# A change to a kernel

A Trainium2 kernel in raw Bass. Each change is traced through the code before it is run; then its result is given, and at the end why.

## The inputs

From the reference program:

~~~python
kernel_name = 'mk_decoder_postln_d1_seqx_r4_8e2ea2'
~~~

The reference program's inputs, by name, type and shape:

~~~text
x: float32 [32, 256, 256]
ctx_1024: float32 [32, 77, 256]
L0_attn_w_qkv: float32 [256, 768]
L0_attn_b_qkv: float32 [768]
L0_attn_w_proj: float32 [256, 256]
L0_attn_b_proj: float32 [256]
L0_xattn_w_q: float32 [256, 1024]
L0_xattn_w_k: float32 [256, 1024]
L0_xattn_w_v: float32 [256, 1024]
L0_xattn_w_o: float32 [1024, 256]
L0_ffn_k0: bool [512, 1024]
L0_ffn_k1: bool [1024, 1024]
L0_ffn_k2: bool [1024, 256]
L0_ffn_s0: float32 []
L0_ffn_s1: float32 []
L0_ffn_s2: float32 []
~~~

## The kernel

This version passes the check below. Parts that the changes do not touch are left out, as marked.

~~~python
from contextlib import ExitStack
import concourse.bass as bass
from concourse import mybir
F32 = mybir.dt.float32
F32R = mybir.dt.float32r
F16 = mybir.dt.float16
BF16 = mybir.dt.bfloat16
U8 = mybir.dt.uint8
ALU = mybir.AluOpType
ACT = mybir.ActivationFunctionType
AX_X = mybir.AxisListType.X
P = 128
# ... lines 13 to 15 left out
def nth(i, per, k):
    return i * per + k
def decoder_layer(nc, x, ctx, w_qkv, b_qkv, w_proj, b_proj, w_q, w_k, w_v, w_o, k0, k1, k2, s0, s1, s2, out):
    B, S, D = x.shape
    SK = ctx.shape[1]
    H = 16
    HD = D // H
    XD = w_q.shape[1] // H
    F = k1.shape[0]
    KD = D // P
    TB = S // P
    NP = H // 2
    KX = w_q.shape[1] // P
    KF = F // P
# ... lines 30 to 32 left out
    ROW_M = 3 * HD
    KST = ROW_M + 1
    NQ = D // HD // 2
    with ExitStack() as stack:
        def sb(name, shape, dt):
            return stack.enter_context(nc.sbuf_tensor(name, shape, dt))
        def sem(name):
            return stack.enter_context(nc.semaphore(name))
        wqkv_h = sb("wqkv_h", [P, KD, 3 * D], F32R)
        wqkv_l = sb("wqkv_l", [P, KD, 3 * D], F32R)
# ... lines 43 to 46 left out
        wk = sb("wk", [P, KD, H * XD], F32)
        wv = sb("wv", [P, KD, H * XD], F32)
        wo_h = sb("wo_h", [P, KX, D], F32R)
        wo_l = sb("wo_l", [P, KX, D], F32R)
        w0 = sb("w0", [P, KD, F], F16)
        w1 = sb("w1", [P, KF, F], F16)
# ... lines 53 to 56 left out
        ident = sb("ident", [P, P], F32)
# ... lines 58 to 65 left out
        x_in = sb("x_in", [P, TB, D], F32)
        xb = sb("xb", [P, TB, D], F32)
        xt_h = sb("xt_h", [P, KD, S], F32R)
        xt_l = sb("xt_l", [P, KD, S], F32R)
        low = sb("low", [P, KX, S], F32R)
        q2_l = low
        high = sb("high", [P, KX, S], F32R)
# ... lines 73 to 79 left out
        qk_h = probs_flat[:, 0:4 * S].bitcast(F32R).rearrange("p (m t) -> p m t", m=4)
        qk_l = probs_flat[:, 4 * S:8 * S].bitcast(F32R).rearrange("p (m t) -> p m t", m=4)
        o_h = sb("o_h", [P, KD, S], F32R)
        o_l = sb("o_l", [P, KD, S], F32R)
        x1 = sb("x1", [P, TB, D], F32)
        c_in = sb("c_in", [SK, D], F32)
        ct = sb("ct", [P, KD, SK + 1], F32)
# ... lines 87 to 90 left out
        o_raw = o2[:, 0:4, :]
# ... lines 92 to 94 left out
        x2 = sb("x2", [P, TB, D], F32)
        x2t_h = sb("x2t_h", [P, KD, S], F16)
        x2t_l = sb("x2t_l", [P, KD, S], F16)
        r0_h = sb("r0_h", [P, KF, S], F16)
        r0_l = sb("r0_l", [P, KF, S], F16)
        r1_h = sb("r1_h", [P, KF, S], F16)
        r1_l = sb("r1_l", [P, KF, S], F16)
# ... lines 102 to 104 left out
        row_max2 = sb("row_max2", [P, TB, P], F32)
        inv_s = row_max2[:].rearrange("p b h -> p (b h)")
        head_rows = sb("head_rows", [P, S], F32R)
        neg_max = head_rows[0:H, :]
        neg_max2 = head_rows
        inv_h = head_rows
        stats = sb("stats", [P, 3, TB, 6], F32)
        mv = sb("mv", [P, 3, TB, 2], F32)
        var_eps = sb("var_eps", [P, 3, TB], F32)
        rstd = sb("rstd", [P, 3, TB], F32)
        ps = stack.enter_context(nc.psum_tensor("ps", [P, 8, 512], F32))
        w_in = [sem(f"w_in{n}") for n in range(4)]
        wkv_in = sem("wkv_in")
        kb_in = sem("kb_in")
        small_in = sem("small_in")
        x_loaded = sem("x_loaded")
        c_loaded = sem("c_loaded")
# ... lines 122 to 128 stand in the diff
        w_high = sem("w_high")
        w_low = sem("w_low")
        w_bin = sem("w_bin")
        coef = sem("coef")
        pe_xt, pe_qk, pe_v, pe_x2t, pe_ct, pe_k2, pe_v2 = (sem("pe_" + n) for n in "xt qk v x2t ct k2 v2".split())
        pe_sq, pe_mt, pe_st, pe_pv, pe_pj, pe_x1t = (sem("pe_" + n) for n in "sq mt st pv pj x1t".split())
        pe_q2, pe_sq2, pe_mt2, pe_st2, pe_pv2, pe_iv, pe_wo = (
            sem("pe_" + n) for n in "q2 sq2 mt2 st2 pv2 iv wo".split())
        pe_z0, pe_z1, pe_z2 = (sem("pe_" + n) for n in "z0 z1 z2".split())
        a_xt, a_qk, a_x2t, a_ct, a_k2, a_v2, a_nm, a_p, a_o, a_oh, a_x1t, a_q2, a_nm2, a_p2, a_o2, a_ih, a_o2h, a_r0, a_r1 = (
            sem("a_" + n) for n in "xt qk x2t ct k2 v2 nm p o oh x1t q2 nm2 p2 o2 ih o2h r0 r1".split())
        d_xt, d_qk, d_v, d_x2t, d_k2, d_v2, d_mx, d_rc, d_on, d_ol, d_y1, d_x1, d_x1t, d_q2, d_mx2, d_is, d_il = (
            sem("d_" + n) for n in "xt qk v x2t k2 v2 mx rc on ol y1 x1 x1t q2 mx2 is il".split())
        d_o2, d_o2l, d_y2, d_x2, d_r0, d_r1, d_y3, d_out = (
            sem("d_" + n) for n in "o2 o2l y2 x2 r0 r1 y3 out".split())
        d_bn = [sem(f"d_bn{n}") for n in range(3)]
        d_ag = [sem(f"d_ag{n}") for n in range(3)]
        g_xb, g_p = sem("g_xb"), sem("g_p")
        passed_dve, passed_pool = sem("passed_dve"), sem("passed_pool")
        g_ve = [sem(f"g_ve{n}") for n in range(3)]
        g_rs = [sem(f"g_rs{n}") for n in range(3)]
# ... lines 150 to 152 left out
        def column_pieces(n, stage, dst):
            if n:
                return [(stage, dst[:])]
            pieces = [(stage[:, :, 2 * D:], dst[:, :, 2 * D:])]
            for kk in range(KD):
                for m in range(2 * KD):
                    src = stage[:, kk, (m // 2) * D:(m // 2 + 1) * D].rearrange("p (n e d) -> p e d n", e=2, d=HD)
# ... lines 160 to 167 stand in the diff
        kb1 = probs[:].rearrange("p a b -> p (a b)").bitcast(U8).rearrange("p (k n) -> p k n", k=KF)
        o2_flat = o2[:].rearrange("p a b -> p (a b)")
        stage_qkv = o2_flat[:, 0:KD * 3 * D].rearrange("p (k n) -> p k n", k=KD)
        stage_p = o2_flat[:, KD * 3 * D:].rearrange("p (k n) -> p k n", k=KD)
        stage_q = o2_flat.rearrange("p (k n) -> p k n", k=KD)
        stage_o = probs_flat.rearrange("p (k n) -> p k n", k=KX)
        split = ((stage_qkv, wqkv_h, wqkv_l), (stage_p, wp_h, wp_l), (stage_q, wq_h, wq_l), (stage_o, wo_h, wo_l))
        @block.sync
        def _(sp):
            sp.dma_start(x_in[:], x[0].rearrange("(b p) d -> p b d", p=P)).then_inc(x_loaded, 16)
            sp.dma_start(c_in[:], ctx[0]).then_inc(c_loaded, 16)
            sp.dma_start(stage_qkv, w_qkv.rearrange("(k p) n -> p k n", p=P)).then_inc(w_in[0], 16)
            sp.dma_start(stage_p, w_proj.rearrange("(k p) n -> p k n", p=P)).then_inc(w_in[1], 16)
            for m in range(2 * KD):
                src = b_qkv[(m // 2) * D:(m // 2 + 1) * D].rearrange("(p e d) -> e d p", e=2, d=HD)[m % 2]
                sp.dma_start(bias_qk[:, m:m + 1], src, allow_slow_non_contiguous=True).then_inc(small_in, 16)
            for b in range(TB):
                sp.dma_start(bias_v[:, b, :], b_qkv[2 * D:3 * D].partition_broadcast(P)).then_inc(small_in, 16)
# ... lines 186 to 191 left out
            sp.dma_start(wk[:], w_k.rearrange("(k p) n -> p k n", p=P)).then_inc(wkv_in, 16)
# ... lines 193 to 198 left out
            def load(j):
                sp.wait_ge(pe_xt, nth(j, 1, 0))
                sp.wait_ge(g_xb, nth(j, 1, 0))
                sp.wait_ge(pe_ct, nth(j, 1, 0))
                sp.dma_start(x_in[:], x_rows[bass.ds(j * S, S), :].rearrange("(b p) d -> p b d", p=P))\
                  .then_inc(x_loaded, 16)
                sp.dma_start(c_in[:], ctx_rows[bass.ds(j * SK, SK), :]).then_inc(c_loaded, 16)
            def head_stacks(j):
                sp.wait_ge(a_qk, nth(j, 4, 4))
                sp.dma_start(qk_d[0], qk_h.bitcast(F32)).then_inc(qk_saved, 16)
                sp.wait_ge(d_qk, nth(j, 4, 4))
                sp.dma_start(qk_d[1], qk_l.bitcast(F32)).then_inc(qk_saved, 16)
                sp.wait_ge(qk_saved, nth(j, 32, 32))
                for dst, at, both, one, done in ((q_st, 0, HD, 0, q_stacked), (k_st, KD, 0, 2 * HD, k_stacked)):
                    for e in range(2):
                        src = qk_d[:, :, at + e, :].rearrange("a (d p) t -> (a d) p t", p=NP)
                        r = 64 * e + both
                        sp.dma_start(dst[r:r + 2 * HD, :, :].bitcast(F32), src).then_inc(done, 16)
                        r = 64 * e + one
                        sp.dma_start(dst[r:r + HD, :, :].bitcast(F32), src[0:HD]).then_inc(done, 16)
            def attention(i, first, f, more=True):
                if more:
                    load(i + 1)
                sp.wait_ge(a_nm, nth(i, 1, 1))
                sp.wait_ge(q_stacked, nth(i, 64, 64))
                for e in range(2):
                    sp.dma_start(q_st[64 * e + ROW_M:64 * e + ROW_M + 1, :, :].bitcast(F32),
# ... lines 226 to 236 stand in the diff
                    head_stacks(i + 1)
            def store(f):
                sp.wait_ge(d_out, nth(f, 2, 2))
# ... lines 240 to 243 left out
            with sp.Fori(1, B - 1) as i:
                attention(i, False, i - 1)
            attention(B - 1, False, B - 2, more=False)
            store(B - 1)
            sp.wait_ge(stored, 16 * B)
        @block.gpsimd
        def _(pool):
            pool.memset(ident[:], 0.0).then_inc(const_pool, 1)
# ... lines 252 to 260 left out
            pool.affine_select(out=head_row[:], in_=head_row[:], compare_op=ALU.is_equal, fill=0.0, base=0,
                               pattern=[[-1, 4], [-32, 4], [0, SK + 1]], channel_multiplier=1).then_inc(const_pool, 1)
# ... lines 263 to 270 left out
            def biased(j):
                pool.wait_ge(x_loaded, nth(j, 16, 16))
                pool.tensor_tensor(xb[:], x_in[:], bias_p[:], ALU.add).then_inc(g_xb, 1)
            def attention(i, first, f, more=True):
                for n in range(NP):
                    pool.wait_ge(a_p, nth(i, NP, n + 1))
# ... lines 277 to 286 left out
            def inverse_deviation(n, i):
                pool.wait_ge(d_ag[n], nth(i, 2, 2))
                pool.sem_inc(passed_pool, 1)
                pool.tensor_scalar(var_eps[:, n, :], mv[:, n, :, 1], EPS, None, ALU.add).then_inc(g_ve[n], 1)
# ... lines 291 to 294 left out
            with pool.Fori(1, B - 1) as i:
                attention(i, False, i - 1)
            attention(B - 1, False, B - 2, more=False)
            inverse_deviation(2, B - 1)
        @block.scalar
        def _(act):
            for n, (stage, high_part, _) in enumerate(split):
                act.wait_ge(w_in[n], 16)
                pieces = column_pieces(n, stage, high_part)
                for src, dst in pieces:
# ... lines 305 to 341 stand in the diff
                        act.wait_ge(pe_pv, nth(i, NP, n - 1))
                    b = 4 + 2 * (n % 2)
                    act.activation(pr[:, n % 2, :, :], ps[:, b:b + 2, P:512], ACT.Exp, scale=SELF_SCALE)\
                       .then_inc(a_p, 1)
                    if n in (5, NP - 1):
                        m = n // 6
                        act.wait_ge(pe_pv, nth(i, NP, 4 * m + 4))
                        act.activation(o_raw[:, 2 * m:2 * m + 2, :], ps[:, 2 + m, :], ACT.Copy).then_inc(a_o, 1)
# ... lines 350 to 362 stand in the diff
                act.wait_ge(pe_mt2, nth(i, 1, 1))
                act.activation(neg_max2[:], ps[:, 2, 0:S], ACT.Copy, scale=-1.0).then_inc(a_nm2, 1)
                if more:
                    transposed_x(i + 1)
                for u in range(5):
                    if u < 4:
                        for e in range(2):
                            act.wait_ge(pe_st2, nth(i, 8, 2 * u + e + 1))
                            if u >= 2:
# ... lines 372 to 382 stand in the diff
                    queries_keys(i + 1, 1)
                for u in range(4):
                    act.wait_ge(d_o2, nth(i, 4, u + 1))
                    act.activation(high[:, 2 * u:2 * u + 2, :], o2[:, 2 * u:2 * u + 2, :], ACT.Copy)\
                       .then_inc(a_o2h, 1)
            def transposed_x2(f):
                act.wait_ge(pe_x2t, nth(f, 1, 1))
                act.activation(x2t_h[:], ps[:, 3, :], ACT.Copy).then_inc(a_x2t, 1)
            transposed_x(0)
            queries_keys(0, 0)
            queries_keys(0, 1)
            attention(0, True, None)
            with act.Fori(1, B - 1) as i:
                attention(i, False, i - 1)
# ... lines 397 to 405 stand in the diff
            dve.memset(v[:], 1.0).then_inc(const_dve, 1)
            dve.memset(kbd_h[:].bitcast(F32), 0.0).then_inc(const_dve, 1)
            dve.memset(row_max2[:], 0.0).then_inc(const_dve, 1)
# ... lines 409 to 431 left out
            dve.tensor_tensor(w0[:], kb0[:, 0:KD, :], kb0[:, KD:2 * KD, :], ALU.subtract).then_inc(w_bin, 1)
            dve.tensor_scalar(w1[:], kb1, ffn_coef[:, 1:2], ffn_coef[:, 2:3], ALU.mult, ALU.add).then_inc(w_bin, 1)
            dve.tensor_scalar(w2[:], kb2, 2.0, -1.0, ALU.mult, ALU.add).then_inc(w_bin, 1)
            dve.wait_ge(w_bin, 1)
            dve.tensor_scalar(w0[:], w0[:], ffn_coef[:, 0:1], None, ALU.mult).then_inc(w_bin, 1)
# ... lines 437 to 441 left out
            def layer_norm_stats(n, y, i):
                for b in range(TB):
                    dve.bn_stats(stats[:, n, b, :], y[:, b, :]).then_inc(d_bn[n], 1)
                for b in range(TB):
                    dve.wait_ge(d_bn[n], nth(i, 2, b + 1))
                    dve.sem_inc(passed_dve, 1)
                    dve.bn_aggr(mv[:, n, b, :], stats[:, n, b, :]).then_inc(d_ag[n], 1)
            def layer_norm_apply(n, dst, y, done, i):
                dve.wait_ge(g_rs[n], nth(i, 1, 1))
# ... lines 451 to 459 stand in the diff
                bank = 4 + h % 4
                for b, keys in enumerate((slice(0, P), slice(S, 2 * S))):
                    k = 2 * h + b
                    width = (b + 1) * P
                    if not (isinstance(i, int) and i == 0 and k < 4):
                        dve.wait_ge(d_mx, nth(i, 2 * H, k - 3))
                    dve.sem_inc(passed_dve, 1)
                    dve.tensor_tensor_reduce(out=junk[:, h % 2, b * P:b * P + width], in0=ps[:, bank, keys],
                                             in1=causal[:, b * P:b * P + width], scale=1.0, scalar=LOWEST,
                                             op0=ALU.add, op1=ALU.max, accum_out=row_max[:, b, h:h + 1])\
                       .then_inc(d_mx, 1)
            def transposed_x(j):
                dve.wait_ge(a_xt, nth(j, 1, 1))
                dve.tensor_tensor(xt_l[:].rearrange("p a b -> p (a b)"), ps[:, 3, :],
# ... lines 474 to 489 stand in the diff
            def self_output_low(i, m):
                dve.wait_ge(a_oh, nth(i, 2, m + 1))
                dve.tensor_tensor(o_l[:, m, :], o_c[:, m, :], o_h[:, m, :].bitcast(F32), ALU.subtract).then_inc(d_ol, 1)
            def attention(i, first, f, first_f=False, more=True):
                for n in range(2):
                    for e in range(2):
# ... lines 496 to 521 stand in the diff
                dve.tensor_copy(v2[:, 512:1024], ps[0:SK, 7, :]).then_inc(d_v2, 1)
                dve.wait_ge(pe_pj, nth(i, 1, 1))
                dve.tensor_tensor(x1[:].rearrange("p a b -> p (a b)"), ps[:, 4, :],
                                  xb[:].rearrange("p a b -> p (a b)"), ALU.add).then_inc(d_y1, 1)
                dve.wait_ge(d_y1, nth(i, 1, 1))
# ... lines 527 to 533 stand in the diff
                        dve.wait_ge(a_q2, nth(i, 4, u + 1))
                        dve.tensor_tensor(q2_l[:, 2 * u:2 * u + 2, :].rearrange("p a b -> p (a b)"), ps[:, 6 + u % 2, :],
                                          q2_h[:, 2 * u:2 * u + 2, :].rearrange("p a b -> p (a b)").bitcast(F32),
                                          ALU.subtract).then_inc(d_q2, 1)
                    if u >= 1:
                        for t in (2 * u - 2, 2 * u - 1):
                            dve.wait_ge(pe_sq2, nth(i, KX, t + 1))
                            at = 64 * (t % 2) + t // 2
                            dve.tensor_reduce(row_max2[:, :, at:at + 33:32],
                                              ps[:, 4 + t % 2, :].rearrange("p (b e k) -> p b e k", b=2, e=2)[:, :, :, 0:SK],
                                              AX_X, ALU.max).then_inc(d_mx2, 1)
                if more:
                    transposed_x(i + 1)
                if not first:
                    ffn_sum(f, first_f)
# ... lines 549 to 553 left out
                if more:
                    queries_keys(i + 1, 0)
                    queries_keys(i + 1, 1)
                for u in range(5):
# ... lines 558 to 562 left out
                    if u < 2 and more:
                        queries_keys(i + 1, u + 2)
                    if u >= 1:
                        dve.wait_ge(a_o2h, nth(i, 4, u))
                        dve.tensor_tensor(low[:, 2 * u - 2:2 * u, :], o2[:, 2 * u - 2:2 * u, :],
                                          high[:, 2 * u - 2:2 * u, :].bitcast(F32), ALU.subtract).then_inc(d_o2l, 1)
# ... lines 569 to 576 stand in the diff
            def transposed_x2(f):
                dve.wait_ge(a_x2t, nth(f, 1, 1))
                dve.tensor_tensor(x2t_l[:].rearrange("p a b -> p (a b)"), ps[:, 3, :],
                                  x2t_h[:].rearrange("p a b -> p (a b)"), ALU.subtract).then_inc(d_x2t, 1)
            def ffn_sum(f, first_f):
                if not first_f:
                    dve.wait_ge(stored, nth(f, 16, 0))
                for b in range(TB):
                    dve.wait_ge(pe_z2, nth(f, 2, b + 1))
                    dve.scalar_tensor_tensor(y3[:, b, :], ps[:, b, 0:D], ffn_coef[:, 3:4], x2[:, b, :],
                                             ALU.mult, ALU.add).then_inc(d_y3, 1)
                dve.wait_ge(d_y3, nth(f, 2, 2))
# ... lines 589 to 592 left out
            for m in range(4):
                queries_keys(0, m)
            self_values(0)
            attention(0, True, None)
            attention(1, False, 0, first_f=True)
            with dve.Fori(2, B - 1) as i:
                attention(i, False, i - 1)
# ... lines 600 to 608 stand in the diff
        def _(pe):
            pe.wait_ge(const_pool, 14)
# ... lines 611 to 614 left out
            def transposes(src, bank, i, done):
                for kk in range(KD):
                    for b in range(TB):
# ... lines 618 to 626 stand in the diff
            def tokens_by_weights(dst, a_h, a_l, b, w_h, w_l, cols, blocks):
                rows = slice(b * P, (b + 1) * P)
                for kk in range(blocks):
                    for n, (a, w) in enumerate(((a_h, w_h), (a_l, w_h), (a_h, w_l))):
# ... lines 631 to 662 stand in the diff
                    pe.wait_ge(d_r1, nth(f, 4, 4))
                rows = slice(b * P, (b + 1) * P)
                for kk in range(KF):
                    pe.matmul(ps[:, b, 0:D], r1_h[:, kk, rows], w2[:, kk, :], start=kk == 0, stop=False)
                    last = pe.matmul(ps[:, b, 0:D], r1_l[:, kk, rows], w2[:, kk, :], start=False, stop=kk == KF - 1)
                last.then_inc(pe_z2, 1)
            def transposed_x2(f):
                pe.wait_ge(d_x2, nth(f, 2, 2))
                transposes(x2, 3, f, pe_x2t)
            def scores_by_query(i, h):
                if h >= 4:
                    pe.wait_ge(d_mx, nth(i, 2 * H, 2 * (h - 3)))
                rows = slice(64 * (h % 2), 64 * (h % 2) + ROW_M)
                for b in range(TB):
                    last = pe.matmul(ps[:, 4 + h % 4, b * S:(b + 1) * S], q_st[rows, h // 2, b * P:(b + 1) * P],
                                     k_st[rows, h // 2, :], start=True, stop=True)
                last.then_inc(pe_sq, 1)
            def scores_by_key(i, n):
                if n >= 2:
                    pe.wait_ge(a_p, nth(i, NP, n - 1))
                for e in range(2):
                    rows = slice(64 * e, 64 * e + KST)
# ... lines 685 to 688 left out
            def values(i, n):
                pe.wait_ge(g_p, nth(i, NP, n + 1))
                for e in range(2):
# ... lines 692 to 694 left out
                    rows = slice(32 * j, 32 * j + 32)
# ... lines 696 to 700 left out
            def cross_scores_by_query(i, t):
                if t >= 2:
                    pe.wait_ge(d_mx2, nth(i, KX, t - 1))
# ... lines 704 to 707 left out
            def cross_scores_by_key(i, u):
                if u >= 2:
                    pe.wait_ge(a_p2, nth(i, 8, 2 * u - 2))
                for e in range(2):
                    rows = slice(64 * e, 64 * e + 64)
                    for t in (2 * u, 2 * u + 1):
                        dst = ps[0:SK, 4 + 2 * (u % 2) + e, (t % 2) * S:(t % 2 + 1) * S]
                        pe.matmul(dst, kbd_h[:, t, e, 0:SK], q2_h[:, t, :], start=True, stop=False)
                        pe.matmul(dst, kbd_h[:, t, e, 0:SK], q2_l[:, t, :], start=False, stop=False)
                        pe.matmul(dst, k2_l[rows, t, 0:SK], q2_h[rows, t, :], start=False, stop=False)
                        last = pe.matmul(dst, head_row[:, t // 2, 2 * (t % 2) + e, 0:SK], neg_max2[:],
                                         start=False, stop=True)
                    last.then_inc(pe_st2, 1)
            def cross_values(i, u):
# ... lines 722 to 724 left out
                for t in (2 * u, 2 * u + 1):
                    for e in range(2):
                        p = probs[0:SK, 2 * (u % 2) + e, (t % 2) * S:(t % 2 + 1) * S]
                        pe.matmul(ps[64 * e:64 * e + 64, 2, (t % 2) * S:(t % 2 + 1) * S],
                                  v2[:, (2 * t + e) * XD:(2 * t + e + 1) * XD], p, start=True, stop=True)
                for t in (2 * u, 2 * u + 1):
                    for e in range(2):
                        p = probs[0:SK, 2 * (u % 2) + e, (t % 2) * S:(t % 2 + 1) * S]
                        j = (2 * t + e) % 4
# ... lines 734 to 750 stand in the diff
                if u >= 2:
                    pe.wait_ge(d_o2, nth(i, 4, u - 1))
                for t in (2 * u, 2 * u + 1):
                    dst = ps[:, 2 + u % 2, (t % 2) * S:(t % 2 + 1) * S]
                    seam = (2 * t + 1) * (SK + 1)
                    pair = head_row[:].rearrange("p u j k -> p (u j k)")[:, seam - XD:seam + XD]
# ... lines 757 to 804 stand in the diff
                                         start=kk == 0, stop=kk == KD - 1)
                    last.then_inc(pe_v2, 1)
                pe.wait_ge(a_oh, nth(i, 2, 2))
                pe.wait_ge(d_ol, nth(i, 2, 2))
                for b in range(TB):
                    last = tokens_by_weights(ps[:, 4, b * D:(b + 1) * D], o_h, o_l, b, wp_h, wp_l, slice(0, D), KD)
# ... lines 811 to 821 stand in the diff
                    if u < 4:
                        if u >= 2:
# ... lines 824 to 853 stand in the diff
                spread_inverse(i, 0)
                spread_inverse(i, 1)
                if more:
# ... lines 857 to 875 stand in the diff
            with pe.Fori(2, B - 1) as i:
                attention(i, False, i - 1)
# ... lines 878 to 886 stand in the diff
        "L0_xattn_w_k", "L0_xattn_w_v", "L0_xattn_w_o", "L0_ffn_k0", "L0_ffn_k1", "L0_ffn_k2", "L0_ffn_s0",
        "L0_ffn_s1", "L0_ffn_s2"]
def kernel(**inputs):
# ... lines 890 to 895 left out
    for name in _INS:
        a = _np.ascontiguousarray(inputs[name])
        arrays[f"in_{name}"] = a
        args.append(nc.dram_tensor(f"in_{name}", a.shape, _mybir.dt.from_np(a.dtype), kind="ExternalInput").ap())
    shape = tuple(inputs["x"].shape)
    args.append(nc.dram_tensor("out_0", shape, _mybir.dt.float32, kind="ExternalOutput").ap())
# ... lines 902 to 904 left out
~~~

## The check

Each version is built for the chip and then run in the instruction-level simulator with its race detector on. The run must end, and the outputs must be finite and agree with the reference within bounds. A version can fail by a data race, a semaphore race, a deadlock, NaN or inf, wrong values, a read of memory that it has not written, or a refusal by the build. The simulator fills memory that was never written with NaN and refuses most reads of bytes that still belong to an earlier tile. The race detector takes semaphore waits and drains, with what follows from them, as order. Queue order serves between TensorE's matmuls and transposes, except in the row-tile case below; on another engine it does not order a compute instruction's write after an earlier compute instruction's read, whatever the distance. It also counts as data races, when nothing orders them, two engines on one PSUM bank and 32-partition quadrant, reads included; two matmuls from different row tiles of one tiling mode into one bank and quadrant; and two Pool instructions in which different Q7 cores both read or both write the same 16 partitions, the cores being counted from each operand's start partition. A wait on an engine's compute instruction covers its earlier compute instructions. Most reads of SBUF or PSUM bytes last written under another tensor's name are refused, padding included.

## Change 1, to the kernel above

~~~diff
--- before.py
+++ after.py
@@ -122,7 +122,7 @@
         q_stacked = sem("q_stacked")
         k_stacked = sem("k_stacked")
         max_stacked = sem("max_stacked")
-        o_packed = sem("o_packed")
+        o_packed = [sem(f"o_packed{m}") for m in range(KD)]
         stored = sem("stored")
         const_pool = sem("const_pool")
         const_dve = sem("const_dve")
@@ -160,8 +160,7 @@
                     pieces.append((src[:, m % 2], dst[:, kk, m * P:(m + 1) * P].rearrange("p (d n) -> p d n", n=NP)))
             return pieces
         qk_d = nc.dram_tensor("qk_scratch", [2, P, 2 * KD, S], F32, kind="Internal").ap()
-        o_d = nc.dram_tensor("o_scratch", [KD, 2, P, S], F32, kind="Internal").ap()
-        qk_saved, o_saved = sem("qk_saved"), sem("o_saved")
+        qk_saved = sem("qk_saved")
         block = stack.enter_context(nc.Block())
         kb0 = r0_h[:].rearrange("p a b -> p (a b)").bitcast(U8).rearrange("p (k n) -> p k n", k=2 * KD)
         kb2 = r0_l[:].rearrange("p a b -> p (a b)").bitcast(U8)[:, 0:KF * D].rearrange("p (k n) -> p k n", k=KF)
@@ -226,11 +225,10 @@
                                  neg_max[e::2, :].bitcast(F32)).then_inc(max_stacked, 16)
                 for m in range(KD):
                     sp.wait_ge(a_o, nth(i, 2, m + 1))
-                    sp.dma_start(o_d[m].rearrange("e p t -> p e t"), o_raw[:, 2 * m:2 * m + 2, :]).then_inc(o_saved, 16)
-                    sp.wait_ge(o_saved, nth(i, 32, 16 * m + 16))
-                    rows = o_d[m].rearrange("e (r two) t -> two (e r) t", two=2)
                     for part, dst in ((1, s_c), (0, o_c)):
-                        sp.dma_start(dst[:, m, :], rows[part]).then_inc(o_packed, 16)
+                        for e in range(2):
+                            sp.dma_start(dst[64 * e:64 * e + 64, m, :], o_raw[part::2, 2 * m + e, :])\
+                              .then_inc(o_packed[m], 16)
                 if not first:
                     store(f)
                 if more:
@@ -305,37 +303,37 @@
                     last = act.activation(dst, src, ACT.Copy)
                 last.then_inc(w_high, 1)
             act.wait_ge(small_in, 16 * 11)
-            def relu(z, r_h, pe_z, done, low_done, f, u):
+            def relu(bank, r_h, pe_z, done, f, u):
                 act.wait_ge(pe_z, nth(f, 4, u + 1))
-                act.activation(r_h[:, 2 * u:2 * u + 2, :], ps[:, u % 2, :], ACT.Relu).then_inc(done, 1)
+                act.activation(r_h[:, 2 * u:2 * u + 2, :], ps[:, bank, :], ACT.Relu).then_inc(done, 1)
             def transposed_x(j):
                 act.wait_ge(pe_xt, nth(j, 1, 1))
                 act.activation(xt_h[:], ps[:, 3, :], ACT.Copy).then_inc(a_xt, 1)
+                act.wait_ge(pe_ct, nth(j, 1, 1))
+                act.activation(ct[:, :, 0:SK], ps[:, 7, 0:2 * P].rearrange("p (k t) -> p k t", k=2)[:, :, 0:SK],
+                               ACT.Copy).then_inc(a_ct, 1)
             def queries_keys(j, u):
                 act.wait_ge(pe_qk, nth(j, 2, u + 1))
                 for m in (2 * u, 2 * u + 1):
-                    act.activation(qk_h[:, m, :], ps[:, 6 + u, (m % 2) * S:(m % 2 + 1) * S], ACT.Identity,
+                    act.activation(qk_h[:, m, :], ps[:, 4 + u, (m % 2) * S:(m % 2 + 1) * S], ACT.Identity,
                                    bias=bias_qk[:, m:m + 1]).then_inc(a_qk, 1)
             def attention(i, first, f, more=True):
-                act.wait_ge(pe_ct, nth(i, 1, 1))
-                act.activation(ct[:, :, 0:SK], ps[:, 2, 0:2 * P].rearrange("p (k t) -> p k t", k=2)[:, :, 0:SK],
-                               ACT.Copy).then_inc(a_ct, 1)
                 for n in range(2):
                     act.wait_ge(pe_k2, nth(i, 2, n + 1))
-                    src = ps[:, 6 + n, :].rearrange("p (m t) -> p m t", m=4)
+                    src = ps[:, 4 + n, :].rearrange("p (m t) -> p m t", m=4)
                     for e in range(2):
                         act.activation(kbd_h[64 * e:64 * e + 64, 4 * n:4 * n + 4, e, 0:SK],
                                        src[64 * e:64 * e + 64, :, 0:SK], ACT.Copy).then_inc(a_k2, 1)
                 if not first:
                     transposed_x2(f)
                     for u in range(4):
-                        relu(ps, r0_h, pe_z0, a_r0, d_r0, f, u)
-                    relu(ps, r1_h, pe_z1, a_r1, d_r1, f, 0)
-                    relu(ps, r1_h, pe_z1, a_r1, d_r1, f, 1)
+                        relu(u, r0_h, pe_z0, a_r0, f, u)
+                    relu(0, r1_h, pe_z1, a_r1, f, 0)
+                    relu(1, r1_h, pe_z1, a_r1, f, 1)
                 act.wait_ge(pe_mt, nth(i, 1, 1))
                 act.activation(neg_max[:], ps[0:H, 2, 0:S], ACT.Copy, scale=-1.0).then_inc(a_nm, 1)
                 if not first:
-                    relu(ps, r1_h, pe_z1, a_r1, d_r1, f, 2)
+                    relu(0, r1_h, pe_z1, a_r1, f, 2)
                 for n in range(NP):
                     act.wait_ge(pe_st, nth(i, NP, n + 1))
                     if n >= 2:
@@ -350,13 +348,13 @@
                 act.wait_ge(d_on, nth(i, 2, 1))
                 act.activation(o_h[:, 0, :], o_c[:, 0, :], ACT.Copy).then_inc(a_oh, 1)
                 if not first:
-                    relu(ps, r1_h, pe_z1, a_r1, d_r1, f, 3)
+                    relu(1, r1_h, pe_z1, a_r1, f, 3)
                 act.wait_ge(pe_v2, nth(i, 2, 1))
                 act.activation(v2[:, 0:512], ps[0:SK, 5, :], ACT.Copy).then_inc(a_v2, 1)
                 act.wait_ge(d_on, nth(i, 2, 2))
                 act.activation(o_h[:, 1, :], o_c[:, 1, :], ACT.Copy).then_inc(a_oh, 1)
                 act.wait_ge(pe_x1t, nth(i, 1, 1))
-                act.activation(xt_h[:], ps[:, 6, :], ACT.Copy).then_inc(a_x1t, 1)
+                act.activation(xt_h[:], ps[:, 3, :], ACT.Copy).then_inc(a_x1t, 1)
                 for u in range(4):
                     act.wait_ge(pe_q2, nth(i, 4, u + 1))
                     act.activation(q2_h[:, 2 * u:2 * u + 2, :], ps[:, 6 + u % 2, :], ACT.Copy).then_inc(a_q2, 1)
@@ -372,11 +370,11 @@
                                 act.wait_ge(pe_pv2, nth(i, 4, u - 1))
                             act.activation(probs[0:SK, 2 * (u % 2) + e, :], ps[0:SK, 4 + 2 * (u % 2) + e, :],
                                            ACT.Exp, scale=CROSS_SCALE).then_inc(a_p2, 1)
+                    if u == 4 and more:
+                        queries_keys(i + 1, 0)
                     if u >= 1:
                         act.wait_ge(pe_pv2, nth(i, 4, u))
                         act.activation(o2[:, 2 * u - 2:2 * u, :], ps[:, 2, :], ACT.Copy).then_inc(a_o2, 1)
-                if more:
-                    queries_keys(i + 1, 0)
                 act.wait_ge(d_is, nth(i, 1, 1))
                 act.activation(inv_h[:], inv_s, ACT.Copy).then_inc(a_ih, 1)
                 if more:
@@ -397,9 +395,9 @@
             attention(B - 1, False, B - 2, more=False)
             transposed_x2(B - 1)
             for u in range(4):
-                relu(ps, r0_h, pe_z0, a_r0, d_r0, B - 1, u)
+                relu(u, r0_h, pe_z0, a_r0, B - 1, u)
             for u in range(4):
-                relu(ps, r1_h, pe_z1, a_r1, d_r1, B - 1, u)
+                relu(u % 2, r1_h, pe_z1, a_r1, B - 1, u)
         @block.vector
         def _(dve):
             dve.memset(k_st[:].bitcast(F32), 1.0).then_inc(const_dve, 1)
@@ -451,9 +449,9 @@
                 for b in range(TB):
                     dve.tensor_scalar(dst[:, b, :], y[:, b, :], mv[:, n, b, 0:1], rstd[:, n, b:b + 1],
                                       ALU.subtract, ALU.mult).then_inc(done, 1)
-            def relu_low(r_h, r_l, high_done, done, f, u):
+            def relu_low(bank, r_h, r_l, high_done, done, f, u):
                 dve.wait_ge(high_done, nth(f, 4, u + 1))
-                dve.scalar_tensor_tensor(r_l[:, 2 * u:2 * u + 2, :], ps[:, u % 2, :].rearrange("p (a t) -> p a t", a=2),
+                dve.scalar_tensor_tensor(r_l[:, 2 * u:2 * u + 2, :], ps[:, bank, :].rearrange("p (a t) -> p a t", a=2),
                                          0.0, r_h[:, 2 * u:2 * u + 2, :], ALU.max, ALU.subtract).then_inc(done, 1)
             def self_max(i, h):
                 dve.wait_ge(pe_sq, nth(i, H, h + 1))
@@ -474,16 +472,16 @@
                                   xt_h[:].rearrange("p a b -> p (a b)").bitcast(F32), ALU.subtract).then_inc(d_xt, 1)
             def queries_keys(j, m):
                 dve.wait_ge(a_qk, nth(j, 4, 2 * (m // 2) + 2))
-                dve.scalar_tensor_tensor(qk_l[:, m, :], ps[:, 6 + m // 2, (m % 2) * S:(m % 2 + 1) * S],
+                dve.scalar_tensor_tensor(qk_l[:, m, :], ps[:, 4 + m // 2, (m % 2) * S:(m % 2 + 1) * S],
                                          bias_qk[:, m:m + 1], qk_h[:, m, :].bitcast(F32),
                                          ALU.add, ALU.subtract).then_inc(d_qk, 1)
             def self_values(j):
                 dve.wait_ge(pe_v, nth(j, 1, 1))
                 dve.tensor_tensor(v[:, :, :, 0::2].rearrange("p b h d -> p (b h) d"),
-                                  ps[:, 5, :].rearrange("p (m d) -> p m d", d=HD),
+                                  ps[:, 6, :].rearrange("p (m d) -> p m d", d=HD),
                                   bias_v[:].rearrange("p b (h d) -> p (b h) d", d=HD), ALU.add).then_inc(d_v, 1)
             def self_output(i, m):
-                dve.wait_ge(o_packed, nth(i, 64, 32 * m + 32))
+                dve.wait_ge(o_packed[m], nth(i, 64, 64))
                 dve.reciprocal(s_c[:, m, :], s_c[:, m, :]).then_inc(d_rc, 1)
                 dve.wait_ge(d_rc, nth(i, 2, m + 1))
                 dve.tensor_tensor(o_c[:, m, :], o_c[:, m, :], s_c[:, m, :], ALU.mult).then_inc(d_on, 1)
@@ -496,26 +494,26 @@
                         dve.wait_ge(a_k2, nth(i, 4, 2 * n + e + 1))
                         rows = slice(64 * e, 64 * e + 64)
                         dve.tensor_tensor(k2_l[rows, 4 * n:4 * n + 4, 0:SK],
-                                          ps[:, 6 + n, :].rearrange("p (m t) -> p m t", m=4)[rows, :, 0:SK],
+                                          ps[:, 4 + n, :].rearrange("p (m t) -> p m t", m=4)[rows, :, 0:SK],
                                           kbd_h[rows, 4 * n:4 * n + 4, e, 0:SK].bitcast(F32), ALU.subtract)\
                            .then_inc(d_k2, 1)
                 if not first:
                     transposed_x2(f)
                     for u in range(4):
-                        relu_low(r0_h, r0_l, a_r0, d_r0, f, u)
+                        relu_low(u, r0_h, r0_l, a_r0, d_r0, f, u)
                 for h in range(10):
                     self_max(i, h)
                 if not first:
-                    relu_low(r1_h, r1_l, a_r1, d_r1, f, 0)
+                    relu_low(0, r1_h, r1_l, a_r1, d_r1, f, 0)
                 for h in range(10, H):
                     self_max(i, h)
                 if not first:
-                    relu_low(r1_h, r1_l, a_r1, d_r1, f, 1)
-                    relu_low(r1_h, r1_l, a_r1, d_r1, f, 2)
+                    relu_low(1, r1_h, r1_l, a_r1, d_r1, f, 1)
+                    relu_low(0, r1_h, r1_l, a_r1, d_r1, f, 2)
                 self_output(i, 0)
                 self_output_low(i, 0)
                 if not first:
-                    relu_low(r1_h, r1_l, a_r1, d_r1, f, 3)
+                    relu_low(1, r1_h, r1_l, a_r1, d_r1, f, 3)
                 self_output(i, 1)
                 self_output_low(i, 1)
                 dve.wait_ge(pe_v2, nth(i, 2, 2))
@@ -527,7 +525,7 @@
                 layer_norm_stats(0, x1, i)
                 layer_norm_apply(0, x1, x1, d_x1, i)
                 dve.wait_ge(a_x1t, nth(i, 1, 1))
-                dve.tensor_tensor(xt_l[:].rearrange("p a b -> p (a b)"), ps[:, 6, :],
+                dve.tensor_tensor(xt_l[:].rearrange("p a b -> p (a b)"), ps[:, 3, :],
                                   xt_h[:].rearrange("p a b -> p (a b)").bitcast(F32), ALU.subtract).then_inc(d_x1t, 1)
                 for u in range(5):
                     if u < 4:
@@ -569,8 +567,7 @@
                 if more:
                     self_values(i + 1)
                 dve.wait_ge(pe_wo, nth(i, 1, 1))
-                dve.tensor_tensor(x2[:].rearrange("p a b -> p (a b)"), ps[:, 4, :],
-                                  x1[:].rearrange("p a b -> p (a b)"), ALU.add).then_inc(d_y2, 1)
+                dve.tensor_tensor(x2[:], ps[:, 0:2, 0:D], x1[:], ALU.add).then_inc(d_y2, 1)
                 dve.wait_ge(d_y2, nth(i, 1, 1))
                 layer_norm_stats(1, x2, i)
                 layer_norm_apply(1, x2, x2, d_x2, i)
@@ -600,9 +597,9 @@
             attention(B - 1, False, B - 2, more=False)
             transposed_x2(B - 1)
             for u in range(4):
-                relu_low(r0_h, r0_l, a_r0, d_r0, B - 1, u)
+                relu_low(u, r0_h, r0_l, a_r0, d_r0, B - 1, u)
             for u in range(4):
-                relu_low(r1_h, r1_l, a_r1, d_r1, B - 1, u)
+                relu_low(u % 2, r1_h, r1_l, a_r1, d_r1, B - 1, u)
             ffn_sum(B - 1, False)
             ffn_norm(B - 1)
         @block.tensor
@@ -618,9 +615,11 @@
                         last = pe.transpose(ps[:, bank, kk * S + b * P:kk * S + (b + 1) * P],
                                             src[:, b, kk * P:(kk + 1) * P], ident[:])
                 last.then_inc(done, 1)
-            def weights_by_tokens(dst, w_h, w_l, cols, a_h, a_l):
-                for kk in range(KD):
-                    for n, (w, a) in enumerate(((w_h, a_h), (w_h, a_l), (w_l, a_h))):
+            def weights_by_tokens(dst, w_h, w_l, cols, a_h, a_l, low_ready=None):
+                for n, (w, a) in enumerate(((w_h, a_h), (w_l, a_h), (w_h, a_l))):
+                    if n == 2 and low_ready:
+                        pe.wait_ge(*low_ready)
+                    for kk in range(KD):
                         last = pe.matmul(dst, w[:, kk, cols], a[:, kk, :], start=kk == 0 and n == 0,
                                          stop=kk == KD - 1 and n == 2)
                 return last
@@ -631,32 +630,29 @@
                         last = pe.matmul(dst, a[:, kk, rows], w[:, kk, cols], start=kk == 0 and n == 0,
                                          stop=kk == blocks - 1 and n == 2)
                 return last
-            def hidden(f, w, blocks, a_h, a_l, m):
-                for kk in range(blocks):
-                    pe.matmul(ps[:, (m // 2) % 2, (m % 2) * S:(m % 2 + 1) * S], w[:, kk, m * P:(m + 1) * P],
-                              a_h[:, kk, :], start=kk == 0, stop=False)
-                    last = pe.matmul(ps[:, (m // 2) % 2, (m % 2) * S:(m % 2 + 1) * S], w[:, kk, m * P:(m + 1) * P],
-                                     a_l[:, kk, :], start=False, stop=kk == blocks - 1)
-                return last
-            def layer0(f, u, first_f):
+            def layer0(f, u):
                 if u == 0:
                     pe.wait_ge(a_x2t, nth(f, 1, 1))
-                    pe.wait_ge(d_x2t, nth(f, 1, 1))
-                if u < 2:
-                    if not first_f:
-                        pe.wait_ge(d_y3, nth(f, 2, u - 1))
-                else:
-                    pe.wait_ge(d_r0, nth(f, 4, u - 1))
-                hidden(f, w0, KD, x2t_h, x2t_l, 2 * u)
-                hidden(f, w0, KD, x2t_h, x2t_l, 2 * u + 1).then_inc(pe_z0, 1)
-            def layer1(f, m):
+                for m in (2 * u, 2 * u + 1):
+                    for half, x2t in enumerate((x2t_h, x2t_l)):
+                        if m == 0 and half == 1:
+                            pe.wait_ge(d_x2t, nth(f, 1, 1))
+                        for kk in range(KD):
+                            last = pe.matmul(ps[:, u, (m % 2) * S:(m % 2 + 1) * S], w0[:, kk, m * P:(m + 1) * P],
+                                             x2t[:, kk, :], start=half == 0 and kk == 0, stop=half == 1 and kk == KD - 1)
+                last.then_inc(pe_z0, 1)
+            def layer1(f, q):
+                m, part = q // 4, q % 4
                 u = m // 2
-                if m == 0:
+                if q == 0:
                     pe.wait_ge(d_r0, nth(f, 4, 4))
-                if m % 2 == 0 and u >= 2:
+                if q % 8 == 0 and u >= 2:
                     pe.wait_ge(d_r1, nth(f, 4, u - 1))
-                last = hidden(f, w1, KF, r0_h, r0_l, m)
-                if m % 2:
+                for kk in (2 * part, 2 * part + 1):
+                    dst = ps[:, u % 2, (m % 2) * S:(m % 2 + 1) * S]
+                    pe.matmul(dst, w1[:, kk, m * P:(m + 1) * P], r0_h[:, kk, :], start=kk == 0, stop=False)
+                    last = pe.matmul(dst, w1[:, kk, m * P:(m + 1) * P], r0_l[:, kk, :], start=False, stop=kk == KF - 1)
+                if q % 8 == 7:
                     last.then_inc(pe_z1, 1)
             def layer2(f, b):
                 if b == 0:
@@ -734,17 +730,23 @@
                         last = pe.matmul(ps[32 * j:32 * j + 32, 3, 0:S], sum_col[:, u, :], p,
                                          start=u == 0, stop=u == 3)
                 last.then_inc(pe_pv2, 1)
-            def queries_keys(j):
-                pe.wait_ge(a_xt, nth(j, 1, 1))
-                pe.wait_ge(d_xt, nth(j, 1, 1))
-                for m in range(4):
-                    last = weights_by_tokens(ps[:, 6 + m // 2, (m % 2) * S:(m % 2 + 1) * S], wqkv_h, wqkv_l,
+            def transposed_inputs(j):
+                pe.wait_ge(x_loaded, nth(j, 16, 16))
+                transposes(x_in, 3, j, pe_xt)
+                pe.wait_ge(c_loaded, nth(j, 16, 16))
+                for kk in range(KD):
+                    last = pe.transpose(ps[:, 7, kk * P:kk * P + SK], c_in[:, kk * P:(kk + 1) * P],
+                                        ident[0:SK, 0:SK])
+                last.then_inc(pe_ct, 1)
+            def queries_keys(j, u):
+                for m in (2 * u, 2 * u + 1):
+                    last = weights_by_tokens(ps[:, 4 + m // 2, (m % 2) * S:(m % 2 + 1) * S], wqkv_h, wqkv_l,
                                              slice(m * P, (m + 1) * P), xt_h, xt_l)
                     if m % 2:
                         last.then_inc(pe_qk, 1)
             def self_values(j):
                 for b in range(TB):
-                    last = tokens_by_weights(ps[:, 5, b * D:(b + 1) * D], xt_h, xt_l, b, wqkv_h, wqkv_l,
+                    last = tokens_by_weights(ps[:, 6, b * D:(b + 1) * D], xt_h, xt_l, b, wqkv_h, wqkv_l,
                                              slice(2 * D, 3 * D), KD)
                 last.then_inc(pe_v, 1)
             def spread_inverse(i, u):
@@ -757,48 +759,44 @@
                     pe.matmul(dst, pair, inv_h[:], start=True, stop=False)
                     last = pe.matmul(dst, pair, inv_l[:], start=False, stop=True)
                 last.then_inc(pe_iv, 1)
+            LEAD = 0
             def attention(i, first, f, first_f=False, more=True):
-                pe.wait_ge(c_loaded, nth(i, 16, 16))
-                for kk in range(KD):
-                    last = pe.transpose(ps[:, 2, kk * P:kk * P + SK], c_in[:, kk * P:(kk + 1) * P], ident[0:SK, 0:SK])
-                last.then_inc(pe_ct, 1)
                 pe.wait_ge(a_ct, nth(i, 1, 1))
                 pe.wait_ge(d_qk, nth(i, 4, 4))
                 for m in range(KX):
                     for kk in range(KD):
-                        last = pe.matmul(ps[:, 6 + m // 4, (m % 4) * P:(m % 4) * P + SK], wk[:, kk, m * P:(m + 1) * P],
+                        last = pe.matmul(ps[:, 4 + m // 4, (m % 4) * P:(m % 4) * P + SK], wk[:, kk, m * P:(m + 1) * P],
                                          ct[:, kk, 0:SK], start=kk == 0, stop=kk == KD - 1)
                     if m % 4 == 3:
                         last.then_inc(pe_k2, 1)
                 if not first:
                     transposed_x2(f)
                     for u in range(4):
-                        layer0(f, u, first_f)
+                        layer0(f, u)
                 pe.wait_ge(q_stacked, nth(i, 64, 64))
                 pe.wait_ge(k_stacked, nth(i, 64, 64))
+                pe.wait_ge(d_k2, nth(i, 4, 4))
                 pe.wait_ge(d_v, nth(i, 1, 1))
-                pe.wait_ge(d_k2, nth(i, 4, 4))
                 for h in range(H):
                     scores_by_query(i, h)
-                    if not first and h in (3, 6, 9, 12):
-                        layer1(f, h // 3 - 1)
+                    if not first and h >= LEAD:
+                        layer1(f, h - LEAD)
                 pe.wait_ge(d_mx, nth(i, 2 * H, 2 * H))
                 for b in range(TB):
                     last = pe.transpose(ps[0:H, 2, b * P:(b + 1) * P], row_max[:, b, :], ident[:])
                 last.then_inc(pe_mt, 1)
                 if not first:
-                    layer1(f, 4)
-                    layer1(f, 5)
+                    for q in range(H - LEAD, 24):
+                        layer1(f, q)
                 pe.wait_ge(max_stacked, nth(i, 32, 32))
                 pe.wait_ge(a_nm, nth(i, 1, 1))
                 for n in range(NP + 1):
                     if n < NP:
                         scores_by_key(i, n)
+                    if n < NP and not first:
+                        layer1(f, 24 + n)
                     if n >= 1:
                         values(i, n - 1)
-                if not first:
-                    layer1(f, 6)
-                    layer1(f, 7)
                 for n in range(2):
                     for kk in range(KD):
                         last = pe.matmul(ps[0:SK, 5 + 2 * n, :], ct[:, kk, 0:SK], wv[:, kk, n * 512:(n + 1) * 512],
@@ -811,11 +809,9 @@
                 last.then_inc(pe_pj, 1)
                 if not first:
                     layer2(f, 0)
-                    layer2(f, 1)
                 pe.wait_ge(d_x1, nth(i, 2, 2))
-                transposes(x1, 6, i, pe_x1t)
+                transposes(x1, 3, i, pe_x1t)
                 pe.wait_ge(a_x1t, nth(i, 1, 1))
-                pe.wait_ge(d_x1t, nth(i, 1, 1))
                 pe.wait_ge(a_v2, nth(i, 1, 1))
                 pe.wait_ge(d_v2, nth(i, 1, 1))
                 for u in range(5):
@@ -824,30 +820,36 @@
                             pe.wait_ge(d_q2, nth(i, 4, u - 1))
                         for t in (2 * u, 2 * u + 1):
                             last = weights_by_tokens(ps[:, 6 + u % 2, (t % 2) * S:(t % 2 + 1) * S], wq_h, wq_l,
-                                                     slice(t * P, (t + 1) * P), xt_h, xt_l)
+                                                     slice(t * P, (t + 1) * P), xt_h, xt_l,
+                                                     (d_x1t, nth(i, 1, 1)) if t == 0 else None)
                         last.then_inc(pe_q2, 1)
                     if u >= 1:
                         pe.wait_ge(a_q2, nth(i, 4, u))
                         cross_scores_by_query(i, 2 * u - 2)
                         cross_scores_by_query(i, 2 * u - 1)
+                if not first:
+                    layer2(f, 1)
                 pe.wait_ge(d_mx2, nth(i, KX, KX))
                 for b in range(TB):
                     last = pe.transpose(ps[:, 2, b * P:(b + 1) * P], row_max2[:, b, :], ident[:])
                 last.then_inc(pe_mt2, 1)
-                if more:
-                    pe.wait_ge(x_loaded, nth(i + 1, 16, 16))
-                    transposes(x_in, 3, i + 1, pe_xt)
+                pe.wait_ge(d_q2, nth(i, 4, 4))
+                if more:
+                    transposed_inputs(i + 1)
                 pe.wait_ge(a_nm2, nth(i, 1, 1))
-                pe.wait_ge(d_q2, nth(i, 4, 4))
                 for u in range(5):
+                    if u == 1 and more:
+                        pe.wait_ge(a_ct, nth(i + 1, 1, 1))
                     if u < 4:
                         cross_scores_by_key(i, u)
                     if u == 1 and more:
                         pe.wait_ge(d_xt, nth(i + 1, 1, 1))
+                    if u == 4 and more:
+                        queries_keys(i + 1, 0)
                     if u >= 1:
                         cross_values(i, u - 1)
                 if more:
-                    queries_keys(i + 1)
+                    queries_keys(i + 1, 1)
                 pe.wait_ge(a_ih, nth(i, 1, 1))
                 pe.wait_ge(d_il, nth(i, 1, 1))
                 pe.wait_ge(a_o2, nth(i, 4, 4))
@@ -857,19 +859,23 @@
                     self_values(i + 1)
                 spread_inverse(i, 2)
                 spread_inverse(i, 3)
-                for b in range(TB):
-                    rows = slice(b * P, (b + 1) * P)
-                    for t in range(KX):
-                        if b == 0 and t % 2 == 0:
-                            pe.wait_ge(a_o2h, nth(i, 4, t // 2 + 1))
+                if not first:
+                    pe.wait_ge(d_y3, nth(f, 2, 2))
+                for t in range(KX):
+                    if t % 2 == 0:
+                        pe.wait_ge(a_o2h, nth(i, 4, t // 2 + 1))
+                    for n, (a, w) in enumerate(((high, wo_h), (high, wo_l), (low, wo_h))):
+                        if t % 2 == 0 and n == 2:
                             pe.wait_ge(d_o2l, nth(i, 4, t // 2 + 1))
-                        for n, (a, w) in enumerate(((high, wo_h), (low, wo_h), (high, wo_l))):
-                            last = pe.matmul(ps[:, 4, b * D:(b + 1) * D], a[:, t, rows], w[:, t, :],
+                        for b in range(TB):
+                            last = pe.matmul(ps[:, b, 0:D], a[:, t, b * P:(b + 1) * P], w[:, t, :],
                                              start=t == 0 and n == 0, stop=t == KX - 1 and n == 2)
                 last.then_inc(pe_wo, 1)
-            pe.wait_ge(x_loaded, 16)
-            transposes(x_in, 3, 0, pe_xt)
-            queries_keys(0)
+            transposed_inputs(0)
+            pe.wait_ge(a_xt, 1)
+            pe.wait_ge(d_xt, 1)
+            queries_keys(0, 0)
+            queries_keys(0, 1)
             self_values(0)
             attention(0, True, None)
             attention(1, False, 0, first_f=True)
@@ -878,9 +884,9 @@
             attention(B - 1, False, B - 2, more=False)
             transposed_x2(B - 1)
             for u in range(4):
-                layer0(B - 1, u, False)
-            for m in range(KF):
-                layer1(B - 1, m)
+                layer0(B - 1, u)
+            for q in range(4 * KF):
+                layer1(B - 1, q)
             for b in range(TB):
                 layer2(B - 1, b)
 _INS = ["x", "ctx_1024", "L0_attn_w_qkv", "L0_attn_b_qkv", "L0_attn_w_proj", "L0_attn_b_proj", "L0_xattn_w_q",
~~~

### Trace

1. The hunks in diff order, with S=D=256, KD=TB=2, KF=KX=NP=8, H=16.
- `o_packed` becomes two semaphores; `o_d` and `o_saved` go.
- SP copies `o_raw` straight into `s_c`/`o_c` with eight strided DMAs.
- ACT: `relu` takes a bank; `ct` moves into `transposed_x`, bank 7; queries/keys and k2 use banks 4, 5; x1t uses bank 3; `queries_keys(i+1,0)` moves into trip 4.
- DVE: matching banks, self values in bank 6, x2 from banks 0 and 1.
- PE: hi/lo order and a late `low_ready` wait; `layer0` over banks 0-3; `layer1` in 32 quarters; `transposed_inputs`; split `queries_keys`; `layer2(f,1)` moved; wo in banks 0 and 1 behind `d_y3`.

2. Packing DMAs. The old view sent partition p=2r+part of plane e to row 64e+r. The new source `o_raw[part::2, 2 * m + e, :]` is [64,256], and the destination `dst[64 * e:64 * e + 64, m, :]` is [64,256]: same map. The partition stride stays in dim 0, which the Trainium skill's DMA page requires. Dtypes matched F32 scratch before, so no cast arises. Each `o_packed[m]` receives 4*16=64 per batch element, and DVE waits `nth(i, 64, 64)`, the full count. Could the two m groups fill each other's count? They have separate semaphores. The next ACT write of `o_raw` is a_o2 in the cross loop, after ACT's waits on `d_on` 1 and 2, which follow both packing waits. Closed.

3. `transposed_inputs(i+1)` writes bank 3 and bank 7. Bank 3 held x1t, read by ACT then DVE; `d_x1t` is waited inside the t=0 group. Bank 7 held q2 for u=3; `pe.wait_ge(d_q2, nth(i, 4, 4))` now stands in front. Later, scores_by_key u=1 writes banks 6, 7, preceded by `pe.wait_ge(a_ct, nth(i + 1, 1, 1))`; cross_values(0) writes banks 2, 3 after the `d_xt` wait. `ct` itself is overwritten after pe_ct(i+1), which PE issues after the v2 matmuls of i. SP's `load(i+1)` needs pe_ct ≥ i+1, the transpose of element i, already issued. No cycle.

4. Can ACT's early `queries_keys(i+1,0)` destroy probabilities? `qk_h` m=0,1 covers floats 0..2S of `probs_flat`, which is plane 0 (u even, e=0). Its last reader is cross_values(2) in PE trip 3, before the matmuls that raise pe_qk in trip 4. Closed for the high part. `qk_l` m=0,1 is plane 2, which cross_values(3) still reads after pe_qk. DVE writes it only after lines 549 to 553, left out. The printed consumers, `d_is` for `inv_s` and `d_il`, place the inverse of the completed sums there; completed sums require pe_pv2 = 4. PE's trip 4 has no new wait that depends on DVE reaching there, so ACT waits for pe_qk, then pe_pv2, in PE's issue order.

5. Bank 4 for `queries_keys(i+1,0)`: last used by scores_by_key u=2, e=0. cross_values(2), in trip 3, consumes its exponentials. Its wait line is left out, but the matmul reads the `probs` those activations write, so the version before also needed that order. Bank 5 and bank 6 (self values) follow cross_values(3) likewise. k2 in banks 4, 5 waits `d_qk` 4. Scores h=0..3 write banks 4-7 after `d_k2` 4 and `d_v` 1.

6. x1t in bank 3: the previous reader is the ACT copy for m=1 (a_o 2). PE has waited a_oh 2, which follows d_on 2, packing and a_o 2. q2 begins with xt_h only; low terms wait `d_x1t` for t=0. Reordering n outside kk gives start only at kk=0,n=0 and stop at kk=1,n=2, six matmuls.

7. `layer0`: u=0..3 writes banks 0..3. Banks 0, 1 last held wo, read for d_y2 and therefore before d_x2, waited in `transposed_x2`. Bank 2 held spread_inverse(2), finished through d_o2 and a_o2h. Bank 3 holds x2t; u=3 follows the `d_x2t` wait at m=0. The removed `d_y3` wait has a successor in front of wo. Layer1 q=0 waits d_r0=4 before bank 0 is rewritten, which also frees bank 2 for row-max transposes and bank 3 for values.

8. `layer1` by hand: q=0..7 bank 0, pe_z1=1; q=8..15 bank 1, pe_z1=2; q=16 waits d_r1=1, fills bank 0; q=24 waits d_r1=2, fills bank 1; q=31 gives 4. Every m visits kk=0..7, with start at 0 and stop at 7. Does it deadlock? At h=15 PE needs self_max(11), behind DVE's r1 u=0, which needs q=7: issued. At q=16 that low is done. ACT's u=1 needs q=15, before pe_mt. ACT's u=2 needs q=23, which follows pe_mt. q=24 needs DVE's u=1, with its high part ready. ACT's u=3 needs q=31, issued in the n=7 trip, and stands after the Exp loop; DVE matches. First, middle and last elements hold; the tail uses q up to 31 with the same banks.

9. layer2(f,0) waits d_r1=4, covering banks 0 and 1; layer2(f,1) runs after q2 without another waiter in between. DVE reaches `ffn_sum` after transposed_x(i+1). PE does not wait d_y3 until before wo, so no cycle. Interleaved wo groups for b=0 and b=1 lie in different banks, so each start flag clears only its own zero region; per b there are 24 matmuls with one start and one stop. DVE's `ps[:, 0:2, 0:D]` is [P,2,256], same as x1 and x2. For i=0 neither bank has an earlier user.

10. Start: transposed_inputs(0) raises pe_xt and pe_ct; ACT yields a_xt then a_ct; PE waits a_xt and d_xt before projections. Low and high of `high`/`low` are waited per pair as a_o2h and d_o2l. No open cycle remains.

11. The riskiest new access is the overlap of query/key outputs with `probs` and bank 4 in trip 4; PE's pe_qk increment after cross_values(2) closes the high part, and the inverse-sum dependency covers the low part. The forecast is a pass, with residual risk in the omitted waits.

Verdict before the run: it passes the check (chance of passing: 84 in 100).

### Result

The version passed the check.

## Why change 1 passed

A near version failed with a data race:

~~~text
PsumBankConflict: PSUM bank conflict (core 0): PE WRITE(ps) and the earlier DVE READ(ps) both use PSUM bank 6, partitions 0-31, and nothing orders them: the earlier instruction is DVE instruction #117 and engine PE is only synchronized with DVE instructions through #116.
Prior Instruction I-1053 : DVE TensorTensor wait:S[a_x1t]>=1 out=[dt.float32r@xt_l_set:[[512, 128], [1, 512]]] in=[dt.float32@ps_set+3072:[[4096, 128], [1, 512]], dt.float32@xt_h_set:[[512, 128], [1, 512]]] op=AluOpType.subtract  update:S[d_x1t]++1
[cut]
~~~

From that version to this one (the hunks that bear on the fault; 8 others are left out):

~~~diff
--- before.py
+++ after.py
@@ -355,5 +355,5 @@
                 act.activation(o_h[:, 1, :], o_c[:, 1, :], ACT.Copy).then_inc(a_oh, 1)
                 act.wait_ge(pe_x1t, nth(i, 1, 1))
-                act.activation(xt_h[:], ps[:, 6, :], ACT.Copy).then_inc(a_x1t, 1)
+                act.activation(xt_h[:], ps[:, 3, :], ACT.Copy).then_inc(a_x1t, 1)
                 for u in range(4):
                     act.wait_ge(pe_q2, nth(i, 4, u + 1))
@@ -526,5 +526,5 @@
                 layer_norm_apply(0, x1, x1, d_x1, i)
                 dve.wait_ge(a_x1t, nth(i, 1, 1))
-                dve.tensor_tensor(xt_l[:].rearrange("p a b -> p (a b)"), ps[:, 6, :],
+                dve.tensor_tensor(xt_l[:].rearrange("p a b -> p (a b)"), ps[:, 3, :],
                                   xt_h[:].rearrange("p a b -> p (a b)").bitcast(F32), ALU.subtract).then_inc(d_x1t, 1)
                 for u in range(5):
@@ -816,5 +811,5 @@
                     layer2(f, 0)
                 pe.wait_ge(d_x1, nth(i, 2, 2))
-                transposes(x1, 6, i, pe_x1t)
+                transposes(x1, 3, i, pe_x1t)
                 pe.wait_ge(a_x1t, nth(i, 1, 1))
                 pe.wait_ge(a_v2, nth(i, 1, 1))
~~~

The easiest place to break is the late low-part wait. PE waits for `a_x1t`, then starts the q2 projection with `xt_h` products. It waits for `d_x1t` only before the third group of t=0. During the first two groups DVE may still be reading the transpose result to form `xt_l`.

`transposes(x1, 3, i, pe_x1t)`, with ACT and DVE reading `ps[:, 3, :]`, keeps this safe. The q2 products go to `ps[:, 6 + u % 2, ...]`, so u=0 writes bank 6, away from that read. Bank 3 is next written by `transposed_inputs(i + 1)`, after the `d_x1t` wait.

The near version kept x1 in bank 6. Its message names a PE write there against I-1053, whose source `ps_set+3072` is 6*512 and whose update is `d_x1t`. PE was synchronized with DVE only through #116, and the read is #117. The PE instruction is cut off; it is likely a high-part q2 matmul of u=0. The kernel before the change also used bank 6, but `pe.wait_ge(d_x1t, nth(i, 1, 1))` stood before all q2 matmuls.

The deciding rule is in the check and the message: two engines on one bank and quadrant need an order. The Trainium skill's PSUM page agrees and calls the collision a hardware error. Chip behaviour of either version is not run.

The trace in hindsight. The forecast was right. Step 6 decided it together with step 3: x1t sits in bank 3, q2 starts on `xt_h`, and bank 3 is reused only after `d_x1t`. Step 6 never sets bank 3 against q2's bank 6, which is the separation that matters, and step 11 ranks the `probs` overlap as riskiest instead.

Step 4 rested on left-out lines 549 to 553 for the low part, and step 5 on a left-out wait in `cross_values`. The pass settles those two orders for the simulator only.

To carry over. When a wait for a low-part subtraction is moved behind the first matmuls that use the high part, check that those matmuls write a different PSUM bank from the one the subtraction still reads, and that this bank is not rewritten before the wait.
